# A change to a kernel

A Trainium2 kernel in Tile. Each change is traced through the code before it is run; then its result is given, and at the end why.

## The inputs

From the reference program:

~~~python
kernel_name = 'mk_macaron_d1_jaxref_r8_c379bd'
_drawn_inputs = setup_inputs
def setup_inputs(seed: int=0):
    np.random.seed(seed)
    _w = jnp.asarray
    def _L0_attn_setup():
        import jax, jax.numpy as jnp
        import numpy as np
        import math
        DIM = 128
        NUM_HEADS = 16
        HEAD_DIM = DIM // NUM_HEADS
        MAX_BIAS = 8.0
        SCALE = HEAD_DIM ** (-0.5)
        def _alibi_slopes(n):
            def pow2(n):
                start = 2.0 ** (-2.0 ** (-(math.log2(n) - 3)))
                return [start * start ** i for i in range(n)]
            if math.log2(n).is_integer():
                return pow2(n)
            c = 2 ** math.floor(math.log2(n))
            return pow2(c) + _alibi_slopes(2 * c)[0::2][:n - c]
        def _rotate_half(t):
            t1, t2 = jnp.split(t, 2, axis=-1)
            return jnp.concatenate([-t2, t1], axis=-1)
        key = jax.random.key(seed)
        k1, k2, k3, k4 = jax.random.split(key, 4)
        B, N, C = (2, 256, DIM)
        x = jax.random.normal(k1, (B, N, C), dtype=jnp.float32)
        qkv_w = jax.random.normal(k2, (3 * C, C), dtype=jnp.float32) * C ** (-0.5)
        proj_w = jax.random.normal(k3, (C, C), dtype=jnp.float32) * C ** (-0.5)
        proj_b = jax.random.normal(k4, (C,), dtype=jnp.float32) * 0.01
        slopes = jnp.asarray(np.array(_alibi_slopes(NUM_HEADS), dtype=np.float32))
        return {'x': x, 'qkv_w': qkv_w, 'proj_w': proj_w, 'proj_b': proj_b, 'slopes': slopes}
    _L0_attn_in = _L0_attn_setup()
    def _L0_ffn_setup():
        import jax, jax.numpy as jnp
        import numpy as np
        D = 128
        F = 352
        E = 8
        TOP_K = 2
        key = jax.random.key(seed)
        ks = jax.random.split(key, 6)
        std = 0.02
        x = jax.random.normal(ks[0], (2, 256, D), dtype=jnp.float32)
        router_w = jax.random.normal(ks[1], (D, E), dtype=jnp.float32) * std
        w1 = jax.random.normal(ks[2], (E, D, F), dtype=jnp.float32) * std
        v1 = jax.random.normal(ks[3], (E, D, F), dtype=jnp.float32) * std
        w2 = jax.random.normal(ks[4], (E, F, D), dtype=jnp.float32) * std
        bias = jnp.zeros((D,), dtype=jnp.float32)
        return {'x': x, 'router_w': router_w, 'w1': w1, 'v1': v1, 'w2': w2, 'bias': bias}
    _L0_ffn_in = _L0_ffn_setup()
    _d = {'L0_attn_x': _L0_attn_in['x'], 'L0_attn_qkv_w': _L0_attn_in['qkv_w'], 'L0_attn_proj_w': _L0_attn_in['proj_w'], 'L0_attn_proj_b': _L0_attn_in['proj_b'], 'L0_attn_slopes': _L0_attn_in['slopes'], 'L0_ffn_router_w': _L0_ffn_in['router_w'], 'L0_ffn_w1': _L0_ffn_in['w1'], 'L0_ffn_v1': _L0_ffn_in['v1'], 'L0_ffn_w2': _L0_ffn_in['w2'], 'L0_ffn_bias': _L0_ffn_in['bias']}
    _x0 = _d['L0_attn_x']
    _d['L0_attn_x'] = jax.random.normal(jax.random.fold_in(jax.random.key(seed), 1), (8, 256, 128), dtype=_x0.dtype)
    del _x0
    return _d
def setup_inputs(seed=0):
    import zlib
    import numpy as np
    out = dict(_drawn_inputs(seed))
    spreads = {'L0_ffn_bias': (0.0, 0.1)}
    factors = {'L0_attn_proj_b': 5.756,
     'L0_ffn_router_w': 8.0,
     'L0_ffn_w1': 8.0,
     'L0_ffn_v1': 8.0,
     'L0_ffn_w2': 8.0}
    for name, (base, spread) in spreads.items():
        noise = np.random.default_rng([zlib.crc32(name.encode()), seed]).standard_normal(out[name].shape)
        drawn = base * np.exp(spread * noise) if base else spread * noise
        out[name] = jnp.asarray(drawn.astype(out[name].dtype))
    for name, factor in factors.items():
        out[name] = (out[name] * factor).astype(out[name].dtype)
    return out
~~~

## The kernel

This version passes the check below. Lines that stand in the diff are not repeated here, as marked.

~~~python
from contextlib import ExitStack
import concourse.bass as bass
import concourse.tile as tile
from concourse import mybir
from concourse.masks import make_identity
from concourse._compat import with_exitstack
F32 = mybir.dt.float32
I32 = mybir.dt.int32
AF = mybir.ActivationFunctionType
ALU = mybir.AluOpType
AX = mybir.AxisListType
P = 128
D = 128
E = 8
F = 352
NB, SEQ = 8, 256
NBLK = 4
TT = 4
TB = TT * P
H, HD = 16, 8
LN_EPS = 1e-5
C2 = 118
WW = 2 * F + 3 * D
REG = NB * SEQ + P
# ... lines 25 to 30 stand in the diff
    tc: tile.TileContext,
    x: bass.AP,
    qkv_wT: bass.AP,
    proj_wT: bass.AP,
    proj_b: bass.AP,
    slopes: bass.AP,
    router_w: bass.AP,
    w1: bass.AP,
    v1: bass.AP,
    w2: bass.AP,
    bias: bass.AP,
    rope: bass.AP,
    out: bass.AP,
):
    nc = tc.nc
    xf = x.rearrange("b (n p) d -> p (b n) d", p=P)
    of = out.rearrange("b (n p) d -> p (b n) d", p=P)
    const = ctx.enter_context(tc.tile_pool(name="const", bufs=1))
    res = ctx.enter_context(tc.tile_pool(name="res", bufs=1))
    work = ctx.enter_context(tc.tile_pool(name="work", bufs=2))
    PS = bass.MemoryType.PSUM
    ps_a = ctx.enter_context(tc.tile_pool(name="ps_a", bufs=4, space=PS))
    ps_b = ctx.enter_context(tc.tile_pool(name="ps_b", bufs=2, space=PS))
    ps_c = ctx.enter_context(tc.tile_pool(name="ps_c", bufs=2, space=PS))
    dram = ctx.enter_context(tc.tile_pool(name="dram", bufs=1, space=bass.MemoryType.DRAM))
    xs0 = []
    for b in range(NBLK):
        t = res.tile([P, TT, D], F32, tag=f"x0_{b}", name=f"x0_{b}")
        nc.sync.dma_start(t, xf[:, b * TT : (b + 1) * TT, :])
        xs0.append(t)
    rw = const.tile([P, E], F32, name="rw")
    nc.scalar.dma_start(rw, router_w)
    wall = const.tile([P, E, WW], F32, name="wall")
    hb = const.tile([P, D], F32, name="hb")
    pb = const.tile([P, D], F32, name="pb")
    sl = const.tile([P, H], F32, name="sl")
    nc.gpsimd.memset(wall[:, :, 2 * F + 2 * D :], 0.0)
    nc.scalar.dma_start(hb, bias.partition_broadcast(P))
    for e in range(E):
        nc.sync.dma_start(wall[:, e, 0:F], w1[e])
        nc.scalar.dma_start(wall[:, e, F : 2 * F], v1[e])
    for e in range(E):
        for c in range(3):
            n = min(C2, F - C2 * c)
            nc.sync.dma_start(
                wall[:n, e, 2 * F + c * D : 2 * F + (c + 1) * D], w2[e, C2 * c : C2 * c + n, :]
            )
    qkvT = const.tile([P, 3 * D], F32, name="qkvT")
    nc.sync.dma_start(qkvT, qkv_wT)
    pwT = const.tile([P, D], F32, name="pwT")
    nc.sync.dma_start(pwT, proj_wT)
    cs = const.tile([P, 2, 2, 2, HD], F32, name="cs")
    nc.sync.dma_start(cs, rope.rearrange("(n p) a b d -> p n a b d", p=P))
    nc.sync.dma_start(pb, proj_b.partition_broadcast(P))
# ... lines 85 to 92 stand in the diff
        out=tri, in_=tri, compare_op=ALU.is_gt, fill=0.0, base=0,
        pattern=[[1, E], [-1, E]], channel_multiplier=0,
    )
    before = const.tile([P, P], F32, name="before")
    nc.gpsimd.memset(before, 1.0)
    nc.gpsimd.affine_select(
        out=before, in_=before, compare_op=ALU.is_gt, fill=0.0, base=0,
        pattern=[[1, P]], channel_multiplier=-1,
    )
    ones = const.tile([P, P], F32, name="ones")
    nc.gpsimd.memset(ones, 1.0)
    def counting(shape, pattern, name):
        ci = const.tile(shape, I32, name=f"{name}_i")
        nc.gpsimd.iota(ci, pattern=pattern, base=0, channel_multiplier=0)
        cf = const.tile(shape, F32, name=name)
        nc.vector.tensor_copy(cf, ci)
        return cf
    regions = counting([P, E], [[REG, E]], "regions")
    steps128 = counting([P, E, 16], [[0, E], [P, 16]], "steps128")
    tiles = counting([P, NT, E], [[1, NT], [0, E]], "tiles")
    upto = const.tile([P, E, E], F32, name="upto")
    nc.gpsimd.memset(upto, 1.0)
    nc.gpsimd.affine_select(
        out=upto, in_=upto, compare_op=ALU.is_ge, fill=0.0, base=0,
        pattern=[[1, E], [-1, E]], channel_multiplier=0,
    )
    zeros = const.tile([P, D], F32, name="zeros")
    nc.gpsimd.memset(zeros, 0.0)
    hs = []
    for i in range(3):
# ... lines 123 to 133 stand in the diff
        nc.gpsimd.memset(t, 0.0)
        nc.gpsimd.memset(t[:, :, :, HD : HD + 1], 1.0)
        vpad.append(t)
    strip = SEQ + P
    alibi = const.tile([P, H, strip], F32, name="alibi")
# ... lines 139 to 145 stand in the diff
            nc.gpsimd.tensor_scalar(
                alibi[:, h, :], df, sl[:, h : h + 1], 8.0, ALU.mult, ALU.mult
            )
            yield
    def run(*gens):
# ... lines 151 to 180 stand in the diff
            self.xs = dram.tile([ROWS, D], F32, tag=f"xs{i}", name=f"xs{i}")
            self.ys = dram.tile([NT * P, D], F32, tag=f"ys{i}", name=f"ys{i}")
            self.pick = res.tile([P, NBLK, 2, TT, E], F32, tag="pick", name=f"pick{i}")
            self.row = res.tile([P, NBLK, 2, TT], I32, tag="row", name=f"row{i}")
            self.out_row = res.tile([P, NBLK, 2, TT], I32, tag="orow", name=f"orow{i}")
            apart(
                nc.scalar.dma_start(
                    self.xs[E * REG :, :].rearrange("(n p) d -> p n d", p=P),
                    zeros.unsqueeze(1).to_broadcast([P, SPARE, D]),
                ),
                f"xs{i}",
# ... lines 192 to 214 stand in the diff
        gt = work.tile(quad, F32, tag="r_gt", name=f"r_gt_{tag}")
# ... lines 216 to 232 stand in the diff
        upon = work.tile([P, TT + 1, E], F32, tag="r_upon", name=f"r_upon_{tag}", bufs=3)
        for t in range(TT):
            nc.vector.tensor_tensor(
                upon[:, t + 1], part.next if t == 0 else upon[:, t], pp[:, 1, t], ALU.add
            )
        row = work.tile(full, F32, tag="r_row", name=f"r_row_{tag}")
# ... lines 239 to 248 stand in the diff
            for t in range(TT):
                ins = nc.gpsimd.indirect_dma_start(
                    out=part.xs, in_=xn[:, t, :], in_offset=None,
# ... lines 252 to 262 stand in the diff
    def ffn_in(i, b):
        return dict(
# ... lines 265 to 279 stand in the diff
        nc.vector.tensor_copy(free, part.next)
        for e in range(E):
            r = nc.sync.value_load(free[0:1, e : e + 1], min_val=0, max_val=E * REG - P)
            apart(nc.sync.dma_start(part.xs[bass.ds(r, P), :], zeros), f"xs{i}")
        cnt = work.tile([P, E], F32, tag="t_cnt", name=f"t_cnt{i}")
        nc.vector.tensor_tensor(cnt, part.next, regions, ALU.subtract)
        more = work.tile([P, E, 16], F32, tag="t_more", name=f"t_more{i}", bufs=1)
        nc.vector.tensor_tensor(
            more, cnt.unsqueeze(2).to_broadcast([P, E, 16]), steps128, ALU.is_gt
        )
        nt = work.tile([P, E], F32, tag="t_nt", name=f"t_nt{i}")
        nc.vector.tensor_reduce(nt, more, AX.X, ALU.add)
        acc = work.tile([P, E, E], F32, tag="t_acc", name=f"t_acc{i}", bufs=1)
        nc.vector.tensor_tensor(
            acc, upto, nt.unsqueeze(1).to_broadcast([P, E, E]), ALU.mult
        )
        end = work.tile([P, E], F32, tag="t_end", name=f"t_end{i}")
        nc.vector.tensor_reduce(end, acc, AX.X, ALU.add)
        past = work.tile([P, NT, E], F32, tag="t_past", name=f"t_past{i}", bufs=1)
        wide = [P, NT, E]
        nc.vector.tensor_tensor(past, tiles, end.unsqueeze(1).to_broadcast(wide), ALU.is_ge)
        eid = work.tile([P, NT], F32, tag="t_eid", name=f"t_eid{i}")
        nc.vector.tensor_reduce(eid, past, AX.X, ALU.add)
        nc.vector.tensor_tensor(past, past, nt.unsqueeze(1).to_broadcast(wide), ALU.mult)
        first = work.tile([P, NT], F32, tag="t_first", name=f"t_first{i}")
        nc.vector.tensor_reduce(first, past, AX.X, ALU.add)
        nc.vector.tensor_tensor(first, tiles[:, :, 0], first, ALU.subtract)
        nc.vector.tensor_scalar(first, first, float(P), None, ALU.mult)
        table = work.tile([P, 2, NT], I32, tag="table", name=f"table{i}")
        nc.vector.scalar_tensor_tensor(
            table[:, 0], eid, float(REG), first, ALU.mult, ALU.add
        )
        nc.vector.tensor_scalar(table[:, 1], eid, float(E - 1), float(WW), ALU.min, ALU.mult)
        part.table = table
        move = work.tile([P, E], F32, tag="t_move", name=f"t_move{i}")
        nc.vector.tensor_tensor(move, end, nt, ALU.subtract)
        nc.vector.scalar_tensor_tensor(
            move, move, float(P), regions, ALU.mult, ALU.subtract
        )
        all_ = [P, NBLK * 2 * TT, E]
        pick = part.pick.rearrange("p b k t e -> p (b k t) e")
        nc.vector.tensor_tensor(pick, pick, move.unsqueeze(1).to_broadcast(all_), ALU.mult)
        by = work.tile([P, NBLK * 2 * TT], F32, tag="t_by", name=f"t_by{i}")
        nc.vector.tensor_reduce(by, pick, AX.X, ALU.add)
        nc.vector.tensor_tensor(
            part.out_row.rearrange("p b k t -> p (b k t)"),
            part.row.rearrange("p b k t -> p (b k t)"), by, ALU.add,
        )
    def ffn(part):
        i = part.i
        make_table(part)
        flat = wall.rearrange("p e w -> p (e w)")
        xts, hts, ws = {}, {}, {}
        def load(j):
            row = nc.sync.value_load(
                part.table[0:1, 0, j : j + 1], min_val=0, max_val=ROWS - P
            )
            xr = work.tile([P, D], F32, tag="xr", name=f"xr{i}_{j}", bufs=6)
            nc.sync.dma_start(xr, part.xs[bass.ds(row, P), :])
            return xr
        xrs = {j: load(j) for j in range(4)}
        def turn_x(j):
            pt = ps_b.tile([P, P], F32, tag="B", name=f"xT{i}_{j}")
            nc.tensor.transpose(pt, xrs.pop(j), ident)
            xts[j] = work.tile([P, P], F32, tag="xT", name=f"xTs{i}_{j}", bufs=3)
            nc.scalar.copy(xts[j], pt)
            ws[j] = nc.tensor.value_load(
                part.table[0:1, 1, j : j + 1], min_val=0, max_val=(E - 1) * WW
            )
        def hidden(j):
            xT = xts.pop(j)
            pg = ps_a.tile([P, F], F32, tag="A", name=f"g{i}_{j}")
            pv = ps_a.tile([P, F], F32, tag="A", name=f"v{i}_{j}")
            nc.tensor.matmul(pg, xT, flat[:, bass.ds(ws[j], F)], start=True, stop=True)
            nc.tensor.matmul(pv, xT, flat[:, bass.ds(ws[j] + F, F)], start=True, stop=True)
            gs = work.tile([P, F], F32, tag="wide", name=f"gs{i}_{j}", bufs=8)
            nc.scalar.activation(gs, pg, AF.Gelu)
            nc.vector.tensor_tensor(hs[j % 3][:, :F], gs, pv, ALU.mult)
        def turn_h(j):
            pt = ps_b.tile([P, 3, P], F32, tag="B", name=f"hT{i}_{j}")
            for c in range(3):
                nc.tensor.transpose(pt[:C2, c, :], hs[j % 3][:, c * C2 : (c + 1) * C2], ident)
            hts[j] = work.tile([P, 3, P], F32, tag="wide", name=f"hTs{i}_{j}", bufs=8)
            nc.vector.tensor_copy(hts[j][:C2], pt[:C2])
        def second(j):
            py = ps_c.tile([P, D], F32, tag="C", name=f"y{i}_{j}")
            for c in range(3):
                nc.tensor.matmul(
                    py, hts[j][:C2, c, :], flat[:C2, bass.ds(ws[j] + 2 * F + c * D, D)],
                    start=(c == 0), stop=(c == 2),
                )
            yo = work.tile([P, D], F32, tag="yo", name=f"yo{i}_{j}", bufs=4)
            nc.scalar.activation(yo, py, AF.Copy, scale=0.5)
            nc.sync.dma_start(part.ys[j * P : (j + 1) * P, :], yo)
        for j in range(NT + 3):
            if j + 4 < NT:
                xrs[j + 4] = load(j + 4)
            if j < NT:
                turn_x(j)
            if 0 <= j - 1 < NT:
                hidden(j - 1)
            if 0 <= j - 2 < NT:
                turn_h(j - 2)
            if 0 <= j - 3 < NT:
                second(j - 3)
# ... lines 385 to 391 stand in the diff
                nc.gpsimd.indirect_dma_start(
# ... lines 393 to 416 stand in the diff
        an[b] = res.tile([P, TB], F32, tag=f"xnT_{b}", name=f"anT_{b}")
# ... lines 418 to 557 stand in the diff
                pp[:, qb, :], oT[:, qb * P : (qb + 1) * P], pwT, start=True, stop=True
            )
# ... lines 560 to 613 stand in the diff
        run(ffn_sum(part1, b, ios2[b], y))
        nc.sync.dma_start(of[:, b * TT : (b + 1) * TT, :], y)
def _rope():
    import numpy as np
    inv = (1.0 / 10000.0 ** (np.arange(0, HD, 2, dtype=np.float32) / np.float32(HD))).astype(np.float32)
    fr = (np.arange(SEQ, dtype=np.float32)[:, None] * inv[None, :]).astype(np.float64)
    sin, cos = np.sin(fr), np.cos(fr)
    cos = np.concatenate([cos, cos], axis=1)
    sin = np.concatenate([-sin, sin], axis=1)
    scale = HD ** -0.5
    table = np.stack(
        [np.stack([cos * scale, cos], axis=1), np.stack([sin * scale, sin], axis=1)], axis=1
    )
    return np.ascontiguousarray(table.astype(np.float32))
def kernel(**inputs):
    import numpy as np
    import concourse.bacc as bacc
    from concourse.bass_utils import run_bass_kernel_spmd
    nc = bacc.Bacc("TRN2", target_bir_lowering=False, num_devices=1)
    given = {k: np.asarray(v) for k, v in inputs.items()}
    laid = {
        "x": given["L0_attn_x"],
        "qkv_wT": given["L0_attn_qkv_w"].T,
        "proj_wT": given["L0_attn_proj_w"].T,
        "proj_b": given["L0_attn_proj_b"],
        "slopes": given["L0_attn_slopes"],
        "router_w": given["L0_ffn_router_w"],
        "w1": given["L0_ffn_w1"],
        "v1": given["L0_ffn_v1"],
        "w2": given["L0_ffn_w2"],
        "bias": given["L0_ffn_bias"],
        "rope": _rope(),
    }
    arrays, args = {}, []
    for name, a in laid.items():
        a = np.ascontiguousarray(a)
        arrays[f"in_{name}_dram"] = a
        args.append(
            nc.dram_tensor(
                f"in_{name}_dram", a.shape, mybir.dt.from_np(a.dtype), kind="ExternalInput"
            ).ap()
        )
    args.append(nc.dram_tensor("out_0_dram", (NB, SEQ, D), F32, kind="ExternalOutput").ap())
    with tile.TileContext(nc) as tc:
        tile_macaron(tc, *args)
    r = run_bass_kernel_spmd(nc, [arrays], core_ids=[0])
    return r.results[0]["out_0_dram"]
~~~

## The check

Each version is built for the chip and then run in the instruction-level simulator with its race detector on. The run must end, and the outputs must be finite and agree with the reference within bounds. A version can fail by a data race, a semaphore race, a deadlock, NaN or inf, wrong values, a read of memory that it has not written, or a refusal by the build. The simulator fills memory that was never written with NaN and refuses most reads of bytes that still belong to an earlier tile. Tile gives a tile its slot at its first write; tiles of one tag take their slots in the order in which the code first writes them, while other ready work may be reordered; a deadlock over slots is found when the kernel is built.

## Change 1, to the kernel above

~~~diff
--- before.py
+++ after.py
@@ -25,6 +25,7 @@
 NT = (2 * NB * SEQ + E * (P - 1)) // P
 SPARE = NT - 2 * NB * SEQ // P
 ROWS = E * REG + SPARE * P
+HOP = 5
 @with_exitstack
 def tile_macaron(
     ctx: ExitStack,
@@ -85,8 +86,8 @@
     nc.sync.dma_start(sl, slopes.partition_broadcast(P))
     ident = const.tile([P, P], F32, name="ident")
     make_identity(nc, ident)
-    eps = const.tile([P, 1], F32, name="eps")
-    nc.vector.memset(eps, LN_EPS)
+    half = const.tile([P, TT], F32, name="half")
+    nc.vector.memset(half, -0.5)
     tri = const.tile([P, E, E], F32, name="tri")
     nc.gpsimd.memset(tri, 1.0)
     nc.gpsimd.affine_select(
@@ -123,11 +124,10 @@
         t = const.tile([P, 3 * C2], F32, tag=f"h{i}", name=f"h{i}")
         nc.gpsimd.memset(t[:, F:], 0.0)
         hs.append(t)
-    qkpad = []
-    for i in range(2):
-        t = const.tile([P, 2, H, 32], F32, tag=f"qkp{i}", name=f"qkp{i}")
-        nc.gpsimd.memset(t, 0.0)
-        qkpad.append(t)
+    mask = const.tile([P, 4], F32, name="mask")
+    nc.vector.tensor_reduce(
+        mask, ident.rearrange("p (i j d) -> p j i d", j=4, d=HD), AX.XY, ALU.add
+    )
     vpad = []
     for i in range(3):
         t = const.tile([P, 2, H, 32], F32, tag=f"vp{i}", name=f"vp{i}")
@@ -139,7 +139,7 @@
     def build_alibi():
         di = work.tile([P, strip], I32, tag="di", name="di", bufs=1)
         nc.gpsimd.iota(di, pattern=[[1, strip]], base=-P, channel_multiplier=-1)
-        df = work.tile([P, strip], F32, tag="df", name="df", bufs=1)
+        df = work.tile([P, 2 * SEQ], F32, tag="qkT", name="df")[:, :strip]
         nc.vector.tensor_copy(df, di)
         nc.vector.tensor_scalar(df, df, 0.0, None, ALU.min)
         for h in range(H):
@@ -151,30 +151,35 @@
         for g in gens:
             for _ in g:
                 pass
-    def ln_stats(xt, tag):
+    def ln_stats(xt, tag, eng):
         st = work.tile([P, TT, 6], F32, tag="st", name=f"st_{tag}")
         mv = work.tile([P, TT, 2], F32, tag="mv", name=f"mv_{tag}", bufs=4)
         for t in range(TT):
             nc.vector.bn_stats(st[:, t, :], xt[:, t, :])
+        for t in range(TT):
             nc.vector.bn_aggr(mv[:, t, :], st[:, t, :])
         rs = work.tile([P, TT], F32, tag="rs", name=f"rs_{tag}", bufs=4)
-        nc.scalar.activation(rs, mv[:, :, 1], AF.Sqrt, bias=eps)
+        nt = work.tile([P, 2, TT], F32, tag="nt", name=f"nt_{tag}", bufs=4)
+        eng.tensor_scalar(nt[:, 0], mv[:, :, 1], LN_EPS, None, ALU.add)
+        nc.gpsimd.tensor_tensor(rs, nt[:, 0], half, ALU.pow)
+        eng.tensor_tensor(nt[:, 1], rs, rs, ALU.mult)
+        eng.tensor_tensor(nt[:, 0], nt[:, 0], nt[:, 1], ALU.mult)
+        eng.tensor_scalar(nt[:, 0], nt[:, 0], -0.5, 1.5, ALU.mult, ALU.add)
+        eng.tensor_tensor(rs, rs, nt[:, 0], ALU.mult)
         return mv, rs
-    def ln_apply(xt, stats, xn, xnT, tag):
+    def ln_apply(xt, stats, xn, xnT, tag, eng):
         mv, rs = stats
-        nc.vector.reciprocal(rs, rs)
-        for t in range(TT):
-            nc.vector.tensor_scalar(
+        for t in range(TT):
+            eng.tensor_scalar(
                 xn[:, t, :], xt[:, t, :], mv[:, t, 0:1], rs[:, t : t + 1],
                 ALU.subtract, ALU.mult,
             )
-        yield
+        yield HOP
         pt = ps_b.tile([P, TB], F32, tag="B", name=f"lnT_{tag}")
         for t in range(TT):
             nc.tensor.transpose(pt[:, t * P : (t + 1) * P], xn[:, t, :], ident)
-        yield
         nc.scalar.copy(xnT, pt)
-        yield
+        yield HOP
     class Part:
         def __init__(self, i):
             self.i = i
@@ -192,23 +197,22 @@
             )
             self.next = regions
             self.table = None
-    def route(part, b, xn, xnT, io, tag):
+    def route(part, b, xn, xnT, io, tag, eng):
         pl = ps_c.tile([P, TT, E], F32, tag="C", name=f"rl_{tag}")
         for t in range(TT):
             nc.tensor.matmul(pl[:, t, :], xnT[:, t * P : (t + 1) * P], rw, start=True, stop=True)
-        yield
         mx = work.tile([P, TT], F32, tag="r_mx", name=f"r_mx_{tag}")
         sc = work.tile([P, TT, E], F32, tag="r_sc", name=f"r_sc_{tag}")
         sm = work.tile([P, TT], F32, tag="r_sm", name=f"r_sm_{tag}")
         full = [P, TT, E]
         nc.vector.tensor_reduce(mx, pl, AX.X, ALU.max)
         nc.vector.tensor_tensor(sc, pl, mx.unsqueeze(2).to_broadcast(full), ALU.subtract)
+        yield 2
         nc.scalar.activation(sc, sc, AF.Exp)
-        yield
+        yield 2
         nc.vector.tensor_reduce(sm, sc, AX.X, ALU.add)
         nc.vector.reciprocal(sm, sm)
-        nc.vector.tensor_tensor(sc, sc, sm.unsqueeze(2).to_broadcast(full), ALU.mult)
-        yield
+        eng.tensor_tensor(sc, sc, sm.unsqueeze(2).to_broadcast(full), ALU.mult)
         quad = [P, TT, E, E]
         other = sc.unsqueeze(2).to_broadcast(quad)
         own = sc.unsqueeze(3).to_broadcast(quad)
@@ -216,17 +220,17 @@
         eq = work.tile(quad, F32, tag="r_eq", name=f"r_eq_{tag}")
         nc.vector.tensor_tensor(gt, other, own, ALU.is_gt)
         nc.vector.tensor_tensor(eq, other, own, ALU.is_equal)
-        nc.vector.tensor_tensor(eq, eq, tri.unsqueeze(1).to_broadcast(quad), ALU.mult)
-        yield
-        nc.vector.tensor_tensor(gt, gt, eq, ALU.add)
+        eng.tensor_tensor(eq, eq, tri.unsqueeze(1).to_broadcast(quad), ALU.mult)
+        eng.tensor_tensor(gt, gt, eq, ALU.add)
+        yield HOP
         rank = work.tile(full, F32, tag="r_rank", name=f"r_rank_{tag}")
         nc.vector.tensor_reduce(rank, gt, AX.X, ALU.add)
         both = work.tile(full, F32, tag="r_both", name=f"r_both_{tag}")
         nc.vector.tensor_scalar(both, rank, 1.5, None, ALU.is_lt)
         pick = part.pick[:, b]
         for k in range(2):
-            nc.vector.tensor_scalar(pick[:, k], rank, float(k), None, ALU.is_equal)
-        yield
+            eng.tensor_scalar(pick[:, k], rank, float(k), None, ALU.is_equal)
+        yield HOP
         pp = ps_c.tile([P, 2, TT, E], F32, tag="C", name=f"rp_{tag}")
         nc.tensor.matmul(pp[:, 0], before, both, start=True, stop=True)
         nc.tensor.matmul(pp[:, 1], ones, both, start=True, stop=True)
@@ -239,10 +243,10 @@
         nc.vector.tensor_tensor(row[:, 0], pp[:, 0, 0], part.next, ALU.add)
         nc.vector.tensor_tensor(row[:, 1:], pp[:, 0, 1:], upon[:, 1:TT], ALU.add)
         part.next = upon[:, TT]
-        yield
         prod = work.tile([P, 2, TT, E], F32, tag="r_prod", name=f"r_prod_{tag}")
         pair = [P, 2, TT, E]
-        nc.vector.tensor_tensor(prod, pick, row.unsqueeze(1).to_broadcast(pair), ALU.mult)
+        eng.tensor_tensor(prod, pick, row.unsqueeze(1).to_broadcast(pair), ALU.mult)
+        yield HOP
         with nc.allow_low_precision("whole numbers below 2**24"):
             nc.vector.tensor_reduce(part.row[:, b], prod, AX.X, ALU.add)
         for k in range(2):
@@ -252,11 +256,11 @@
                     out_offset=bass.IndirectOffsetOnAxis(ap=part.row[:, b, k, t : t + 1], axis=0),
                 )
                 apart(ins, f"xs{part.i}")
-        yield
         prod = work.tile([P, 2, TT, E], F32, tag="r_prod", name=f"r_prodw_{tag}")
-        nc.vector.tensor_tensor(prod, pick, sc.unsqueeze(1).to_broadcast(pair), ALU.mult)
+        eng.tensor_tensor(prod, pick, sc.unsqueeze(1).to_broadcast(pair), ALU.mult)
+        yield HOP
         nc.vector.tensor_reduce(io["wt"], prod, AX.X, ALU.add)
-        yield
+        yield 1
     def apart(ins, group):
         tc.declare_no_dep(ins.ins, group=group, reason="rows of their own")
         tc.add_to_no_dep_group(group, ins.ins)
@@ -265,15 +269,15 @@
             wt=res.tile([P, 2, TT], F32, tag=f"wt_{b}", name=f"wt{i}_{b}"),
             xb=res.tile([P, TT, D], F32, tag=f"xb_{b}", name=f"xb{i}_{b}"),
         )
-    def ffn_prep(part, b, xt, stats, io):
+    def ffn_prep(part, b, xt, stats, io, eng):
         i = part.i
         nc.gpsimd.tensor_tensor(
             io["xb"], xt, hb.unsqueeze(1).to_broadcast([P, TT, D]), ALU.add
         )
         xn = res.tile([P, TT, D], F32, tag=f"xn_{b}", name=f"xn{i}_{b}")
-        xnT = work.tile([P, TB], F32, tag="et", name=f"xnT{i}_{b}", bufs=8)
-        yield from ln_apply(xt, stats, xn, xnT, f"f{i}_{b}")
-        yield from route(part, b, xn, xnT, io, f"f{i}_{b}")
+        xnT = work.tile([P, TB], F32, tag="xnT", name=f"xnT{i}_{b}")
+        yield from ln_apply(xt, stats, xn, xnT, f"f{i}_{b}", eng)
+        yield from route(part, b, xn, xnT, io, f"f{i}_{b}", eng)
     def make_table(part):
         i = part.i
         free = work.tile([P, E], I32, tag="t_free", name=f"t_free{i}")
@@ -385,7 +389,7 @@
     def ffn_sum(part, b, io, to):
         i = part.i
         yg = [
-            work.tile([P, TT, D], F32, tag="et", name=f"yg{i}_{b}_{k}", bufs=8) for k in range(2)
+            work.tile([P, TT, D], F32, tag="yg", name=f"yg{i}_{b}_{k}") for k in range(2)
         ]
         for t in range(TT):
             for k in range(2):
@@ -393,24 +397,23 @@
                     out=yg[k][:, t, :], out_offset=None, in_=part.ys,
                     in_offset=bass.IndirectOffsetOnAxis(ap=part.out_row[:, b, k, t : t + 1], axis=0),
                 )
-        yield
+        yield 4 * HOP
         for t in range(TT):
             for k in range(2):
                 nc.vector.scalar_tensor_tensor(
                     to[:, t, :], yg[k][:, t, :], io["wt"][:, k, t : t + 1],
                     io["xb"][:, t, :] if k == 0 else to[:, t, :], ALU.mult, ALU.add,
                 )
-            if t % 2:
-                yield
+            yield 1
     ios = [ffn_in(0, b) for b in range(NBLK)]
     nc.vector.tensor_scalar(hb, hb, 0.5, None, ALU.mult)
     part0 = Part(0)
     for b in range(NBLK):
-        run(ffn_prep(part0, b, xs0[b], ln_stats(xs0[b], f"f0_{b}"), ios[b]))
+        run(ffn_prep(part0, b, xs0[b], ln_stats(xs0[b], f"f0_{b}", nc.vector), ios[b], nc.vector))
     ffn(part0)
     run(build_alibi())
     x1b, an = {}, {}
-    def post1(b):
+    def post1(b, eng):
         x1 = work.tile([P, TT, D], F32, tag="x1", name=f"x1_{b}")
         yield from ffn_sum(part0, b, ios[b], x1)
         x1b[b] = res.tile([P, TT, D], F32, tag=f"xb_{b}", name=f"x1b_{b}")
@@ -418,140 +421,119 @@
         nc.gpsimd.tensor_tensor(
             x1b[b], x1, pb.unsqueeze(1).to_broadcast([P, TT, D]), ALU.add
         )
-        st = ln_stats(x1, f"a_{b}")
-        yield
-        xn = work.tile([P, TT, D], F32, tag="et", name=f"an_{b}", bufs=8)
-        yield from ln_apply(x1, st, xn, an[b], f"a_{b}")
+        st = ln_stats(x1, f"a_{b}", eng)
+        xn = work.tile([P, TT, D], F32, tag="an", name=f"an_{b}", bufs=1)
+        yield from ln_apply(x1, st, xn, an[b], f"a_{b}", eng)
     seqs = {}
     def att_prep(s):
         blk, off = s // 2, (s % 2) * SEQ
         qT = work.tile([P, 4, SEQ], F32, tag="qT", name=f"qT_{s}")
-        kT = work.tile([P, 4, SEQ], F32, tag="kT", name=f"kT_{s}")
+        qkT = work.tile([P, 2, SEQ], F32, tag="qkT", name=f"qkT_{s}")
         vs = vpad[s % 3]
-        seqs[s] = (qT, kT, vs)
+        seqs[s] = (qT, qkT, vs)
         pads = []
         for t in range(2):
             pq = ps_c.tile([P, 3 * D], F32, tag="C", name=f"qkv_{s}_{t}")
             nc.tensor.matmul(
                 pq, an[blk][:, off + t * P : off + (t + 1) * P], qkvT, start=True, stop=True
             )
-            yield
             nc.scalar.copy(
                 vs[:, t, :, 0:HD], pq[:, 2 * D :].rearrange("p (h d) -> p h d", d=HD)
             )
-            qk = pq[:, : 2 * D].rearrange("p (a h d) -> p a h d", a=2, d=HD)
+            qk = work.tile([P, 2, H, HD], F32, tag="qk", name=f"qk_{s}_{t}")
+            nc.scalar.copy(qk, pq[:, : 2 * D].rearrange("p (a h d) -> p a h d", a=2, d=HD))
             t1 = work.tile([P, 2, H, HD], F32, tag="t1", name=f"t1_{s}_{t}")
             t2 = work.tile([P, 2, H, HD], F32, tag="t2", name=f"t2_{s}_{t}")
             def tab(i, d0, d1):
                 return cs[:, t, i, :, d0:d1].unsqueeze(2).to_broadcast([P, 2, H, d1 - d0])
             h2 = HD // 2
-            nc.vector.tensor_tensor(t1, qk, tab(0, 0, HD), ALU.mult)
-            nc.vector.tensor_tensor(t2[:, :, :, 0:h2], qk[:, :, :, h2:HD], tab(1, 0, h2), ALU.mult)
-            nc.vector.tensor_tensor(t2[:, :, :, h2:HD], qk[:, :, :, 0:h2], tab(1, h2, HD), ALU.mult)
-            pad = qkpad[t]
-            nc.gpsimd.tensor_tensor(pad[:, :, :, 0:HD], t1, t2, ALU.add)
-            pads.append(pad)
-            yield
-        for a, dst in ((0, qT), (1, kT)):
-            for g2 in range(2):
-                pt = ps_b.tile([P, 2, SEQ], F32, tag="B", name=f"qkT_{s}_{a}_{g2}")
-                for gi in range(2):
-                    g = g2 * 2 + gi
-                    for t in range(2):
-                        nc.tensor.transpose(
-                            pt[:, gi, t * P : (t + 1) * P],
-                            pads[t][:, a, g * 4 : (g + 1) * 4, :].rearrange("p h d -> p (h d)"),
-                            ident,
-                        )
-                if g2 == 0:
-                    nc.scalar.copy(dst[:, 0:2, :], pt)
-                else:
-                    nc.vector.tensor_copy(dst[:, 2:4, :], pt)
-                yield
-    def scores(s, g, st):
-        qT, kT, _ = seqs[s]
-        ps = [
-            ps_a.tile([P, 2, SEQ], F32, tag="A", name=f"s_{s}_{g}_{j}") for j in range(4)
-        ]
-        for qb in range(2):
-            for j in range(4):
-                r = slice(32 * j, 32 * j + HD)
+            nc.gpsimd.tensor_tensor(t1, qk, tab(0, 0, HD), ALU.mult)
+            nc.gpsimd.tensor_tensor(t2[:, :, :, 0:h2], qk[:, :, :, h2:HD], tab(1, 0, h2), ALU.mult)
+            nc.gpsimd.tensor_tensor(t2[:, :, :, h2:HD], qk[:, :, :, 0:h2], tab(1, h2, HD), ALU.mult)
+            nc.gpsimd.tensor_tensor(t1, t1, t2, ALU.add)
+            pads.append(t1)
+            yield HOP
+        pt = ps_b.tile([P, 2, SEQ], F32, tag="B", name=f"qkT_{s}")
+        for a in range(2):
+            for t in range(2):
+                nc.tensor.transpose(
+                    pt[:, a, t * P : (t + 1) * P],
+                    pads[t][:, a].rearrange("p h d -> p (h d)"), ident,
+                )
+        nc.scalar.copy(qkT, pt)
+        for j in range(4):
+            nc.gpsimd.tensor_scalar(qT[:, j, :], qkT[:, 0, :], mask[:, j : j + 1], None, ALU.mult)
+        yield HOP
+    sb = [ps_a.tile([P, 2, SEQ], F32, tag="A", name=f"s_{i}") for i in range(4)]
+    def scores(s, j, qb):
+        qT, qkT, _ = seqs[s]
+        for i in range(4):
+            r = slice(32 * i, 32 * i + 32)
+            nc.tensor.matmul(
+                sb[i][:, qb, :], qT[r, j, qb * P : (qb + 1) * P], qkT[r, 1, :],
+                start=True, stop=True,
+            )
+    def exps(j, qb, es, least):
+        for i in range(4):
+            h = 4 * i + j
+            nc.vector.tensor_tensor_reduce(
+                out=es[i][:, qb, :], in0=sb[i][:, qb, :],
+                in1=alibi[:, h, P * (1 - qb) : P * (1 - qb) + SEQ],
+                scale=-1.0, scalar=3.0e38, op0=ALU.add, op1=ALU.min,
+                accum_out=least[:, qb, h : h + 1],
+            )
+            nc.scalar.activation(
+                es[i][:, qb, :], es[i][:, qb, :], AF.Exp,
+                bias=least[:, qb, h : h + 1], scale=-1.0,
+            )
+    def turn(s, j, i, es):
+        pt = ps_b.tile([P, 2, SEQ], F32, tag="B", name=f"eT_{s}_{j}_{i}")
+        for kc in range(2):
+            for qb in range(2):
+                nc.tensor.transpose(
+                    pt[:, kc, qb * P : (qb + 1) * P], es[i][:, qb, kc * P : (kc + 1) * P], ident
+                )
+        et = work.tile([P, 2, SEQ], F32, tag="et", name=f"et_{s}_{j}_{i}", bufs=8)
+        if i % 2:
+            nc.scalar.copy(et, pt)
+        else:
+            nc.vector.tensor_copy(et, pt)
+        return et
+    def values(s, j, ets):
+        vs = seqs[s][2]
+        po = ps_c.tile([P, SEQ], F32, tag="C", name=f"o_{s}_{j}")
+        for kc in range(2):
+            for i in range(4):
                 nc.tensor.matmul(
-                    ps[j][:, qb, :], qT[r, g, qb * P : (qb + 1) * P], kT[r, g, :],
-                    start=True, stop=True,
-                )
-        es = []
-        for j in range(4):
-            h = 4 * g + j
-            ex = work.tile([P, 2, SEQ], F32, tag="wide", name=f"ex_{s}_{h}", bufs=8)
-            for qb in range(2):
-                nc.vector.tensor_tensor_reduce(
-                    out=ex[:, qb, :], in0=ps[j][:, qb, :], in1=alibi[:, h, P * (1 - qb) : P * (1 - qb) + SEQ],
-                    scale=-1.0, scalar=3.0e38, op0=ALU.add, op1=ALU.min,
-                    accum_out=st["least"][:, qb, h : h + 1],
-                )
-                nc.scalar.activation(
-                    ex[:, qb, :], ex[:, qb, :], AF.Exp,
-                    bias=st["least"][:, qb, h : h + 1], scale=-1.0,
-                )
-            es.append(ex)
-        return es
-    def turn(s, g, es):
-        ets = []
-        for j in range(4):
-            pt = ps_b.tile([P, 2, SEQ], F32, tag="B", name=f"eT_{s}_{g}_{j}")
-            for kc in range(2):
-                for qb in range(2):
-                    nc.tensor.transpose(
-                        pt[:, kc, qb * P : (qb + 1) * P],
-                        es[j][:, qb, kc * P : (kc + 1) * P], ident,
-                    )
-            et = work.tile([P, 2, SEQ], F32, tag="et", name=f"et_{s}_{g}_{j}", bufs=8)
-            if j % 2:
-                nc.scalar.copy(et, pt)
-            else:
-                nc.vector.tensor_copy(et, pt)
-            ets.append(et)
-        return ets
-    def values(s, g, ets):
-        _, _, vs = seqs[s]
-        po = ps_c.tile([P, SEQ], F32, tag="C", name=f"o_{s}_{g}")
-        for kc in range(2):
-            for j in range(4):
-                nc.tensor.matmul(
-                    po[32 * j : 32 * (j + 1), :], vs[:, kc, 4 * g + j, :], ets[j][:, kc, :],
+                    po[32 * i : 32 * (i + 1), :], vs[:, kc, 4 * i + j, :], ets[i][:, kc, :],
                     start=(kc == 0), stop=(kc == 1),
                 )
-        oT = work.tile([P, SEQ], F32, tag="og", name=f"og_{s}_{g}")
+        oT = work.tile([P, SEQ], F32, tag="og", name=f"og_{s}_{j}")
         nc.scalar.copy(oT, po)
         return oT
-    def normalize(s, g, oT, st):
-        if g == 0:
-            st["o"] = work.tile([P, 2, D], F32, tag="o", name=f"os_{s}")
-        pt = ps_b.tile([P, 2, 4, 32], F32, tag="B", name=f"ogT_{s}_{g}")
+    def normalize(s, j, oT, o):
+        pt = ps_b.tile([P, 2, 4, 32], F32, tag="B", name=f"ogT_{s}_{j}")
         for qb in range(2):
             nc.tensor.transpose(
-                pt[:, qb, :, :].rearrange("p j d -> p (j d)"), oT[:, qb * P : (qb + 1) * P], ident
-            )
-        rs = work.tile([P, 2, 4], F32, tag="ars", name=f"ars_{s}_{g}")
+                pt[:, qb, :, :].rearrange("p i d -> p (i d)"), oT[:, qb * P : (qb + 1) * P], ident
+            )
+        rs = work.tile([P, 2, 4], F32, tag="ars", name=f"ars_{s}_{j}")
         nc.vector.reciprocal(rs, pt[:, :, :, HD])
-        w = 4 * HD
         nc.vector.tensor_tensor(
-            st["o"][:, :, g * w : (g + 1) * w].rearrange("p q (j d) -> p q j d", d=HD),
+            o.rearrange("p q (i j d) -> p q i j d", j=4, d=HD)[:, :, :, j, :],
             pt[:, :, :, 0:HD], rs.unsqueeze(3).to_broadcast([P, 2, 4, HD]), ALU.mult,
         )
     x2 = {}
-    def att_post(s, st):
+    def att_post(s, o):
         blk, t0 = s // 2, (s % 2) * 2
         if t0 == 0:
             x2[blk] = res.tile([P, TT, D], F32, tag=f"x0_{blk}", name=f"x2_{blk}")
-        o = st["o"]
         pt = ps_b.tile([P, SEQ], F32, tag="B", name=f"oT_{s}")
         for qb in range(2):
             nc.tensor.transpose(pt[:, qb * P : (qb + 1) * P], o[:, qb, :], ident)
         oT = work.tile([P, SEQ], F32, tag="oT", name=f"oTs_{s}")
         nc.scalar.copy(oT, pt)
-        yield
+        yield HOP
         pp = ps_c.tile([P, 2, D], F32, tag="C", name=f"pr_{s}")
         for qb in range(2):
             nc.tensor.matmul(
@@ -560,54 +542,84 @@
         nc.vector.tensor_tensor(
             x2[blk][:, t0 : t0 + 2, :], pp, x1b[blk][:, t0 : t0 + 2, :], ALU.add
         )
-        yield
+        yield 1
     ios2, part1 = [], Part(1)
-    def block_post(b):
-        st = ln_stats(x2[b], f"f1_{b}")
+    def block_post(b, eng):
+        st = ln_stats(x2[b], f"f1_{b}", eng)
         ios2.append(ffn_in(1, b))
-        yield
-        yield from ffn_prep(part1, b, x2[b], st, ios2[b])
-    posts = [post1(b) for b in range(NBLK)]
-    run(posts[0], att_prep(0))
-    side = posts[1:]
-    def advance(n):
+        yield HOP
+        yield from ffn_prep(part1, b, x2[b], st, ios2[b], eng)
+    side, now = [], 0
+    def add(gen, first=False):
+        entry = [gen, now]
+        side.insert(0 if first else len(side), entry)
+        return entry
+    def point(n=1):
+        nonlocal now
         for _ in range(n):
-            while side and next(side[0], "end") == "end":
-                side.pop(0)
-            if not side:
-                return
-    steps = [(s, g) for s in range(NB) for g in range(4)]
-    st, turned, summed, es = {}, {}, {}, {}
-    for n in range(len(steps) + 3):
-        nxt = None
-        if n < len(steps):
-            s, g = steps[n]
-            if g == 0:
-                st[s] = dict(least=work.tile([P, 2, H], F32, tag="least", name=f"least_{s}"))
-                if s + 1 < NB:
-                    run(posts[(s + 1) // 2])
-                    nxt = att_prep(s + 1)
-                    side.insert(0, nxt)
-            es[n] = scores(s, g, st[s])
-        if n - 3 in summed:
-            s, g = steps[n - 3]
-            normalize(s, g, summed.pop(n - 3), st[s])
-            if g == 3:
-                side.append(att_post(s, st[s]))
-                if s % 2 == 1:
-                    side.append(block_post(s // 2))
-        if n - 2 in turned:
-            s, g = steps[n - 2]
-            summed[n - 2] = values(s, g, turned.pop(n - 2))
-        if n - 1 in es:
-            s, g = steps[n - 1]
-            turned[n - 1] = turn(s, g, es.pop(n - 1))
-        advance(4)
-        if n < len(steps) and steps[n][1] == 3 and steps[n][0] + 1 < NB:
-            run(prep)
-        if nxt is not None:
-            prep = nxt
-    run(*side)
+            now += 1
+            for entry in side:
+                if entry[1] <= now:
+                    w = next(entry[0], None)
+                    if w is None:
+                        side.remove(entry)
+                    else:
+                        entry[1] = now + w
+                    break
+    def finish(entry):
+        if entry in side:
+            run(entry[0])
+            side.remove(entry)
+    run(post1(0, nc.vector), att_prep(0))
+    steps = [(s, j) for s in range(NB) for j in range(4)]
+    ENG = mybir.EngineType
+    os, ets, summed, es = {}, {}, {}, {}
+    prep, posts = None, {b: add(post1(b, nc.gpsimd)) for b in range(1, NBLK)}
+    with tc.manual_schedule(engines={ENG.PE, ENG.DVE, ENG.Activation}):
+        for n in range(len(steps) + 3):
+            live = n < len(steps)
+            if live:
+                s, j = steps[n]
+                if j == 0:
+                    if prep is not None:
+                        finish(prep)
+                    least = work.tile([P, 2, H], F32, tag="least", name=f"least_{s}")
+                    os[s] = work.tile([P, 2, D], F32, tag="o", name=f"os_{s}", bufs=3)
+                    if s + 1 < NB:
+                        if (s + 1) % 2 == 0:
+                            finish(posts[(s + 1) // 2])
+                        prep = add(att_prep(s + 1), first=True)
+                es[n] = [
+                    work.tile([P, 2, SEQ], F32, tag="wide", name=f"ex_{s}_{4 * i + j}", bufs=8)
+                    for i in range(4)
+                ]
+            new = []
+            for qb in range(2):
+                if live:
+                    scores(s, j, qb)
+                    exps(j, qb, es[n], least)
+                point()
+                if n - 1 in es:
+                    for i in (2 * qb, 2 * qb + 1):
+                        new.append(turn(*steps[n - 1], i, es[n - 1]))
+                        point()
+                if qb == 0 and n - 2 in ets:
+                    summed[n - 2] = values(*steps[n - 2], ets.pop(n - 2))
+                    point()
+            if n - 3 in summed:
+                ds, dj = steps[n - 3]
+                normalize(ds, dj, summed.pop(n - 3), os[ds])
+                if dj == 3:
+                    add(att_post(ds, os[ds]))
+                    if ds % 2 == 1:
+                        b = ds // 2
+                        add(block_post(b, nc.gpsimd if b + 1 < NBLK else nc.vector))
+            point()
+            if new:
+                ets[n - 1] = new
+                es.pop(n - 1)
+        while side:
+            point()
     ffn(part1)
     for b in range(NBLK):
         y = work.tile([P, TT, D], F32, tag="x1", name=f"y_{b}")
~~~

### Trace

1. The diff in order.
- `HOP = 5`: a delay counted in points.
- `eps` becomes `half` [P,4] = -0.5. `qkpad` goes and `mask` [P,4] comes from `ident`. `df` moves to tag `qkT`.
- `ln_stats`: the ScalarE square root becomes a Pool `pow` and one Newton step. `eng` is VectorE or Pool.
- `ln_apply` and `route`: some operations go to `eng`, and yields now carry integers.
- `ffn_prep`, `ffn_sum` and `post1`: `xnT`, `yg` and `an` get tags of their own instead of `et`.
- `att_prep`: one `qkT` tile, and `qT` masked four ways. `scores`, `exps`, `turn`, `values` and `normalize` now take heads 4i+j.
- `sb`: four PSUM tiles of tag `A`, made once.
- `att_post` and `block_post` yield integers. `add`, `point` and `finish` replace `advance`. The loop runs under `manual_schedule` for PE, DVE and Activation.

2. Normalisation. `nt[:, 0]` = v = var + eps, and `rs` = v^-0.5. Then `nt[:, 1]` = rs², `nt[:, 0]` = v·rs², then 1.5 - 0.5·v·rs², and `rs` is multiplied by it. That is a Newton step on 1/sqrt(v), and the old `reciprocal` has gone from `ln_apply`, so the value is right. All operands are SBUF, and each is written on a line above its read. `half` is set whole by its memset.

3. Is the head layout consistent? Partition of q and k is h·8+d = 32i+8j+d. `mask` sums `ident` over i and d, leaving 1 where the partition has index j. `qT[r, j]` with r = 32i..32i+31 keeps only head 4i+j, and `qkT[r, 1, :]` supplies the keys; the other 24 rows multiply zero. `exps` uses `alibi[:, 4i+j]`, `values` uses `vs[:, kc, 4 * i + j, :]` into quadrant i, and `normalize` writes index `[:, :, :, j, :]` of (i j d). The output order is h·8+d. Consistent.

4. PSUM. `sb[i]` is 2·256·4 = 2048 bytes, one bank. Row tiles i = 0..3 write four different banks, which the Trainium skill demands of row tiles. In `values`, the four column tiles share one bank in different quadrants, so each `start` clears only its own quadrant. Pools take 4+2+2 = 8 banks. Every `B` and `C` tile is written and read within one generator segment: `pl` is last read before `yield 2`, and `pp` before the `yield HOP` after `prod`. Pool never touches PSUM: `qk` is first copied out by ScalarE, and `eng` operations in `route` use `sc`, `sm`, `gt`, `eq`, `tri`, `rank`, `pick`, `row` and `prod`, all SBUF.

5. Slots under fixed engine order. `wide` has 8: es[n] and es[n-1] make 8, and es[n-2] was last read in iteration n-1. `et` has 8: 4 of ets[n-2] plus 2 new ones before `values` releases the four. No cycle there.

6. Posts in flight. `post1(1..3)` are all in `side`. `yg` has two slots, both taken by one post, so post 2's gathers wait for post 1's four `scalar_tensor_tensor` segments. Those precede post 2's on DVE, since `point` picks the first eligible entry in list order. `x1` has two slots: post 3 needs post 1's, whose last use is issued before post 1's `yield HOP`. No circular wait appears.

7. Space: removed are `qkpad` (8 KiB), `kT` (8 KiB) and `df` (1.5 KiB). Added are `xnT` 4, `yg` 4, `an` 2, `qk` 2, `qkT` 4 and one more `o` slot at 1 KiB, plus under 1 KiB of small ones. Growth is about nil.

8. The new side queue. Formerly `advance` stepped `side[0]` until it ended, so `att_post` completed before `block_post` started. Now an entry that yielded w sleeps for w points while `point` runs the next eligible one. Does any entry depend on a sleeping one? `add(att_post(ds, os[ds]))` and `add(block_post(...))` come together when ds is odd and dj is 3. `att_post` does transposes and `nc.scalar.copy(oT, pt)`, then `yield HOP`; only after that does it write `x2[blk][:, t0 : t0 + 2, :]`. `block_post` begins with `st = ln_stats(x2[b], ...)` and no yield before it.

9. Points by hand. Iteration 0 has 3 points, iteration 1 has 7, and later ones have 8. The start of n=4 is at now=26, and the start of n=10 is at 74. The pair for s=1 (step 7) is added at n=10, before that iteration's last `point()`, at now=81.

10. Could other entries fill the gap? `post1(1)` gathers at 2 and is finished by `finish(posts[1])` at n=4. `att_prep(2)` runs at 27, 32, 37 and 42; `post1(2)` runs its sums at 28 to 31, its normalisation at 33 and its transposes at 38; `post1(3)` follows from 34, and all end around 50. `att_post(0)`, added at n=6, is over by about 57. `att_prep(3)`, added at n=8 (now=58), ends by about 74. At 81 the queue is [`att_post(1)`, `block_post(0)`].

11. Point 82: `att_post(1)` runs its first segment, next eligible at 87. Point 83: it sleeps, so `block_post(0)` runs and `nc.vector.bn_stats(st[:, t, :], xt[:, t, :])` reads x2[0] for t = 0..3. Rows t = 0,1 came from `att_post(0)`. Rows t = 2,3 are written only at point 87 or later. No `finish` covers it: n=11 is j=3, and `finish` handles only `prep` and `posts`.

12. Can Tile put it right? Dependencies follow traced order, so the later write becomes a write after this read, not its producer. The read comes first on every schedule. `x2[0]` takes the slot of tag `x0_0`, and the bytes of t = 2,3 still hold the earlier `xs0[0]` tile.

13. Weighing. Layout, slots and banks close. The read in `block_post(0)` of the half of `x2[0]` that no traced write has filled is certain, and is met inside the attention loop before any output. The simulator refuses bytes of an earlier tile, so a refused read is forecast ahead of wrong values. A refusal by the builder of an operand such as the Pool `pow` is only a remote alternative; the Trainium skill does not say.

Verdict before the run: it reads memory that it has not written, or goes out of bounds (chance of passing: 4 in 100).

### Result

The version read memory that it had not written, or went out of bounds.

~~~text
RuntimeError: Attempt to read data for sbuf tensor x2_0_3289 (id: 463) accessed memory that's potentially conflicting with
  - x0_0_75 (line 59, id: 6)
~~~

## Trying a fix

Steps 8 and 11 found this fault. The message's `x2_0` is the tile that `block_post(0)` reads, and `x0_0`, from line 59, is the earlier holder of the slot of tag `x0_0`. Rows t = 2,3 belong to `att_post(1)`, still asleep, so the repair must trace that generator to its end first.

~~~diff
--- before.py
+++ after.py
@@ -545,5 +545,6 @@
         yield 1
     ios2, part1 = [], Part(1)
-    def block_post(b, eng):
+    def block_post(b, o, eng):
+        yield from att_post(2 * b + 1, o)
         st = ln_stats(x2[b], f"f1_{b}", eng)
         ios2.append(ffn_in(1, b))
@@ -611,8 +612,9 @@
                 normalize(ds, dj, summed.pop(n - 3), os[ds])
                 if dj == 3:
-                    add(att_post(ds, os[ds]))
-                    if ds % 2 == 1:
+                    if ds % 2 == 0:
+                        add(att_post(ds, os[ds]))
+                    else:
                         b = ds // 2
-                        add(block_post(b, nc.gpsimd if b + 1 < NBLK else nc.vector))
+                        add(block_post(b, os[ds], nc.gpsimd if b + 1 < NBLK else nc.vector))
             point()
             if new:
~~~

One entry now runs `att_post(2 * b + 1, o)` to its end before `ln_stats` reads `x2[b]`, whatever the delays. The even sequence's entry is added four iterations earlier and needs only two segments, so it is over by then. `block_post` starts a few points later and still ends before the next one is added; no tile or slot is added. A fault hidden later, in routing on Pool or in the closing loop, is the remaining risk. Chance of passing: 82 in 100.

The patched version passed the check.

The run confirms that the simulator accepts the new order; nothing was run on a chip. The patch cures the fault: every segment of the odd `att_post` is traced before `ln_stats` reads the tile. It gives up only the freedom of `block_post` to start during that sleep, which was never sound. The even sequence's entry still rests on having been added four iterations earlier, as the forecast says.

## Why change 1 failed

Tile derives dependencies from traced order: a write traced after a read waits for that read and cannot supply its data. A consumer must therefore be traced after its producer's write, and a sleeping generator has not traced its own yet. The kernel before the change was protected because `advance` stepped `side[0]` until it ended.

A chip would be harmed as well (not run): the code takes the mean and variance of rows t = 2,3 from old input data.

The trace in hindsight. The verdict before the run was right. Steps 8, 10, 11 and 12 decided it and hold, with the counts of step 9 up to 81. Step 9 is false in "later ones have 8": iteration 33 has 4 points and iteration 34 has 3, since `es` and then `ets` have run out. The count to 83 does not depend on it. Step 13 left the Pool `pow` open for the build; the patched version keeps that line, so the check accepts it. The trace named no second fault, and the run of the patched version showed none.

To carry over. When a run-to-completion queue of generators becomes one that lets entries sleep, check every pair of entries that can be in the queue at once for a reader that can start while its producer sleeps before its write; Tile orders by traced order and cannot restore the intended one.
